# A change to a kernel

A Trainium2 kernel in raw Bass. Each change is traced through the code before it is run; then its result is given, and at the end why.

## The inputs

From the reference program:

~~~python
kernel_name = 'mk_vit_tower_d1_tok_img768_r4_f95233'
~~~

The reference program's inputs, by name, type and shape:

~~~text
x: float32 [64, 3, 96, 96]
L0_tok_proj_w: float32 [192, 768]
L0_tok_proj_b: float32 [192]
L0_tok_cls_token: float32 [1, 1, 192]
L0_tok_pos_embedding: float32 [1, 37, 192]
L0_attn_W_lin: float32 [576, 192]
L0_attn_b_lin: float32 [576]
L0_attn_conv_w: float32 [576, 1, 3]
L0_attn_conv_b: float32 [576]
L0_attn_W_out: float32 [192, 192]
L0_attn_b_out: float32 [192]
L0_attn_h_param: float32 [2, 192, 512]
L0_attn_win_b: float32 [1, 192, 1]
L0_attn_alphas: float32 [1, 192, 1]
L0_attn_Bmat: float32 [2, 1, 192, 1]
L0_ffn_weights_in: float32 [21, 192]
L0_ffn_weights_out: float32 [21, 192]
~~~

## The kernel

This version passes the check below. Parts that the changes do not touch are left out, as marked.

~~~python
from contextlib import ExitStack
import numpy as np
import concourse.bass as bass
from concourse import mybir
F32 = mybir.dt.float32
ALU = mybir.AluOpType
ACT = mybir.ActivationFunctionType
AX_X = mybir.AxisListType.X
IMAGES = 64
CHANNELS_IN, SIDE, PATCH = 3, 96, 16
PATCHES = (SIDE // PATCH) ** 2
SEQ = PATCHES + 1
HALF_ROWS = 126
ROWS = HALF_ROWS + 1
PAIR_IMAGES = 2 * HALF_ROWS // PATCHES
TILES = -(-IMAGES * PATCHES // HALF_ROWS)
TAIL_ROWS = IMAGES * PATCHES - (TILES - 1) * HALF_ROWS
D = 192
KDIM = CHANNELS_IN * PATCH * PATCH
KCH = KDIM // 128
GROUPS = 3
DG = D // GROUPS
ORDERS = 2
ZC = (ORDERS + 1) * D
ZCH = [(c, min(128, ZC - c)) for c in range(0, ZC, 128)]
EPS = 1e-5
MAXLEN = 512
NODES = 21
TREE = 31
BATCH = 4
USLOTS = 3 * BATCH
STEPS = [list(range(t, min(t + BATCH, TILES))) for t in range(0, TILES, BATCH)]
WIDE = 1 + BATCH * HALF_ROWS
SPARE_STEPS = [3]
GSEQ = GROUPS * SEQ
PITCH = 2 * SEQ
def run_words(channels):
    return (channels - 1) * PITCH + SEQ
BLK = 8
NBLK = DG // BLK
LATE = 3
HALVES = [sum(STEPS[:LATE], []), sum(STEPS[LATE:], [])]
def build(nc, xT, wproj, posb, wlinA, wlinB, convw, woutA, woutB, filt, fpar, lags, ident, wffi, wffo, out):
    ctx = ExitStack()
    with ctx:
        def sb(name, shape):
            return ctx.enter_context(nc.sbuf_tensor(name, shape, F32))
        def sem(name):
            return ctx.enter_context(nc.semaphore(name))
        bank = [ctx.enter_context(nc.psum_tensor(f"bank{i}", [128, 512], F32)) for i in range(8)]
        ident_sb = sb("ident_sb", [128, 128])
# ... lines 52 to 60 left out
        wffo_sb = sb("wffo_sb", [128, D])
# ... lines 62 to 75 left out
        ROW = (ORDERS + 1) * D
# ... lines 77 to 87 left out
        scratch = nc.dram_tensor("filter_rows", [ORDERS, D, PITCH], F32, kind="Internal").ap()
        tokens = nc.dram_tensor("token_rows", [IMAGES * PATCHES + 1, ROW], F32, kind="Internal").ap()
        toep_sb = [sb(f"toep{i}_sb", [128, DG * GSEQ]) for i in range(ORDERS)]
        toep = [m[0:GSEQ, :].rearrange("p (a b) -> p a b", b=GSEQ) for m in toep_sb]
        HALF_DG = DG // 2
        late_image = IMAGES - -(-run_words(HALF_DG) // (ORDERS * DG))
        strip1_sb = sb("strip1_sb", [GSEQ, run_words(HALF_DG)])
        STRIPS = [(0, 0, DG, toep_sb[1][0:GSEQ, 0:run_words(DG)]),
# ... lines 96 to 98 left out
        AHEAD = DG * GSEQ // (KCH * ROWS)
        def images(t):
            if t < BATCH:
                return xbuf[:, t, :]
            if t < BATCH + AHEAD:
                return toep_sb[0][:, (t - BATCH) * KCH * ROWS:(t - BATCH + 1) * KCH * ROWS]
            return xbuf[:, (t - AHEAD) % BATCH, :]
        def images_free(queue, t):
            if t >= BATCH + AHEAD:
                before = t - AHEAD - BATCH if t < AHEAD + 2 * BATCH else t - BATCH
                queue.wait_ge(tok_ready, before + 1)
        zflat = zc[:, 0].rearrange("p a b -> p (a b)")
        ytmp = [zflat[0:GSEQ, k * 512:(k + 1) * 512].rearrange("p (b d) -> p b d", d=BLK) for k in range(2)]
# ... lines 112 to 117 left out
        used = [0]
        def part(n):
            used[0] += n
            return tflat[:, used[0] - n:used[0]]
        act_ = [part(len(ts) * NODES).rearrange("p (t n) -> p t n", n=NODES) for ts in HALVES]
        sgn = [part(len(ts) * 15).rearrange("p (t n) -> p t n", n=15) for ts in HALVES]
        reach = [part(len(ts) * (TREE + 1)).rearrange("p (t n) -> p t n", n=TREE + 1) for ts in HALVES]
        coef = [part(len(ts) * (TREE + 1)).rearrange("p (t n) -> p t n", n=TREE + 1) for ts in HALVES]
        q = [part(len(ts) * 8).rearrange("p (t n) -> p t n", n=8) for ts in HALVES]
        last = [part(len(ts) * 6).rearrange("p (t n) -> p t n", n=6) for ts in HALVES]
        sums = [part(len(ts) * 2).rearrange("p (t n) -> p t n", n=2) for ts in HALVES]
        coefT = sb("coefT", [128, 2, BATCH * ROWS])
        warm = coefT[:, :, :].rearrange("p a b -> p (a b)")
        WARM_START, WARM_MOVE = 2, 4
# ... lines 132 to 182 left out
        h2_ready = sem("h2_ready")
# ... lines 184 to 187 left out
        n2_ready = sem("n2_ready")
        n2T_ready = sem("n2T_ready")
        n2T_copied = sem("n2T_copied")
        logit_ready = sem("logit_ready")
        gelu_ready = sem("gelu_ready")
        tree = sem("tree")
        coef_ready = sem("coef_ready")
        cT_ready = sem("cT_ready")
        cT_copied = sem("cT_copied")
        ffn_ready = sem("ffn_ready")
        f_copied = sem("f_copied")
        out_early = sem("out_early")
        out_ready = sem("out_ready")
        stored = sem("stored")
        BACK = {1: [0], 2: [1], 3: [2, 3]}
        BLOCKS_AT = {(1, 1): [0], (2, 0): [1], (2, 1): [2], (3, 0): [3, 4], (3, 1): [5, 6], (4, 0): [7, 8]}
        LAST = len(STEPS) - 1
        def back(g, c):
            return [STEPS[g][k] for k in BACK.get(c, []) if 0 <= g and k < len(STEPS[g])]
        def at(g, k):
            return STEPS[g][k:k + 1] if 0 <= g < len(STEPS) and k >= 0 else []
        def pairs_of(g):
            return list(range(STEPS[g][0] // 2, STEPS[g][-1] // 2 + 1))
        def order(g, k):
            return (k + 3) % len(ZCH) if g == LAST else k
        def columns(g):
            n = min(BATCH * HALF_ROWS, IMAGES * PATCHES - g * BATCH * HALF_ROWS)
            return slice(0 if g == 0 else 1, 1 + n), n // PATCHES
        def turned_in(g, c):
            return pairs_of(g)[c - 2:c - 1] if g < len(STEPS) and c >= 2 else []
        def turned_behind(t):
            p = (t - BATCH - 3) // BATCH * 2 + (t - BATCH - 3) % BATCH
            return [p] if t >= BATCH + 3 and (t - BATCH - 3) % BATCH < 2 else []
        def logits_behind(t):
            return [t // BATCH - 2] if t >= 2 * BATCH and t % BATCH == 1 else []
        PAIRS = [ts[k:k + 2] for ts in STEPS for k in range(0, len(ts), 2)]
        V_FIRST = STEPS[-1][:2], STEPS[-1][2:]
        TURNS = [list(range(s + a, min(s + b, IMAGES), 2))
                 for s in range(0, IMAGES, 2 * PAIR_IMAGES) for a, b in ((0, 8), (8, 14)) if s + a < IMAGES]
        def staged(t):
            return (spare if t // BATCH in SPARE_STEPS else stage)[0:ROWS, t % BATCH:]
        def gates(t):
            return staged(t)[:, 0, D:].rearrange("p (g a d) -> p g a d", g=GROUPS, a=ORDERS)
        def slot_free(queue, t):
            step = t // BATCH
            if step == SPARE_STEPS[0]:
                queue.wait_ge(tok_ready, TILES)
            elif step:
                p = (t - BATCH * (2 if step > SPARE_STEPS[0] else 1)) // 2
                queue.wait_ge(written[p], 16 * (2 if p == 0 else 1))
        def strips(queue, n):
            i, first, channels, dst = STRIPS[n]
            queue.wait_ge(filt_saved, 16 * 2)
            n_words = run_words(channels)
            for g in range(GROUPS):
                src = bass.AP(scratch.tensor, (i * D + g * DG + first) * PITCH, [[1, SEQ - 1], [1, n_words]])
                queue.dma_start(dst[g * SEQ:(g + 1) * SEQ - 1, :], src).then_inc(toep_in[n], 16)
            src = bass.AP(scratch.tensor, (i * D + first) * PITCH + SEQ - 1, [[DG * PITCH, GROUPS], [1, n_words]])
            queue.dma_start(dst[SEQ - 1:GSEQ:SEQ, :], src).then_inc(toep_in[n], 16)
        EARLY = LATE * BATCH // 2
        f_sb = [toep_sb[1][0:ROWS, k * 2 * D:(k + 1) * 2 * D] for k in range(EARLY)]
        def f_rows(p):
            return h[:, 2 * p:min(2 * p + 2, TILES)].rearrange("p t d -> p (t d)")
        def added(queue, p):
            if p < EARLY:
                queue.wait_ge(out_early, p + 1)
            else:
                queue.wait_ge(out_ready, p - EARLY + 1)
        DVE_SCALES = STEPS[-1][0]
        POOL_PAIR = DVE_SCALES // 2 - 1
        def to_memory(queue, t, n, rows, first, last, signal):
            dst = bass.AP(tokens.tensor, t * HALF_ROWS * ROW + first, [[ROW, rows], [HALF_ROWS * ROW, n], [1, last - first]])
            queue.dma_start(dst, staged(t)[1:1 + rows, 0:n, first:last]).then_inc(signal, 16)
        def v_back(queue, image, n, signal):
            for g in range(GROUPS):
                src = bass.AP(tokens.tensor, image * PATCHES * ROW + g * DG, [[ROW, PATCHES], [PATCHES * ROW, n], [1, DG]])
                queue.dma_start(V3[g * SEQ + 1:(g + 1) * SEQ, image:image + n], src).then_inc(signal, 16)
        def gates_back(queue, image, n, signal):
            w = ORDERS * DG
            for g in range(GROUPS):
                src = bass.AP(tokens.tensor, image * PATCHES * ROW + D + g * w, [[ROW, PATCHES], [PATCHES * ROW, n], [1, w]])
                queue.dma_start(G3[g * SEQ + 1:(g + 1) * SEQ, image:image + n].rearrange("p b a d -> p b (a d)"),
                                src).then_inc(signal, 16)
        def write_rows(queue, p):
            queue.wait_ge(gate_ready, 2 * p + 2)
            queue.wait_ge(vtok_ready, 2 * p + 2)
            to_memory(queue, 2 * p, 2, HALF_ROWS, 0, ROW, written[p])
            if p == 0:
                dst = bass.AP(tokens.tensor, IMAGES * PATCHES * ROW, [[ROW, 1], [1, ROW]])
                queue.dma_start(dst, staged(0)[0:1, 0]).then_inc(written[0], 16)
        def read_rows(queue, p, v_signal, g_signal):
            queue.wait_ge(written[p], 16 * (2 if p == 0 else 1))
            if PAIR_IMAGES * (p + 1) > late_image:
                queue.wait_ge(toep_made, 2 * GROUPS)
            v_back(queue, PAIR_IMAGES * p, PAIR_IMAGES, v_signal)
            gates_back(queue, PAIR_IMAGES * p, PAIR_IMAGES, g_signal)
        def position_zero(queue, v_signal, g_signal):
            queue.wait_ge(toep_made, 2 * GROUPS)
            w, at0 = ORDERS * DG, IMAGES * PATCHES * ROW
            for g in range(GROUPS):
                src = bass.AP(tokens.tensor, at0 + g * DG, [[ROW, 1], [0, IMAGES], [1, DG]])
                queue.dma_start(V3[g * SEQ:g * SEQ + 1], src).then_inc(v_signal, 16)
                src = bass.AP(tokens.tensor, at0 + D + g * w, [[ROW, 1], [0, IMAGES], [1, w]])
                queue.dma_start(G3[g * SEQ:g * SEQ + 1].rearrange("p b a d -> p b (a d)"), src).then_inc(g_signal, 16)
        def f_bank(p):
            return bank[(3, 0, 1, 4)[p % 4]]
        def cT_bank(g):
            return bank[5 if g % 2 else 7]
        THREE = len(ZCH) * (len(STEPS) - 2)
        def z_bank(n):
            return bank[4 + n % 2] if n < THREE else bank[(0, 5, 4)[(n - THREE) % 3]]
        def v_bank(t):
            return bank[1 if t % 2 else 7]
        def xs_bank(t):
            return bank[3 if t % 2 else 6]
        def tok_bank(t):
            return bank[t % 2 if t < 2 * BATCH else 0]
        def y_block(n):
            return bank[[0, 1, 4, 5][n % 4]][0:GSEQ, :].rearrange("p (b d) -> p b d", d=BLK)
        block = ctx.enter_context(nc.Block())
        @block.sync
        def _(sp):
            sp.dma_start(wproj_sb[:, 0:KCH // 2, :], wproj[:, 0:KCH // 2]).then_inc(w_first[0], 16)
            def load(t):
                sp.dma_start(images(t), xT[t]).then_inc(x_in[t], 16)
            load(0)
            sp.dma_start(wproj_sb[:, KCH // 2:, :], wproj[:, KCH // 2:]).then_inc(w_first[1], 16)
            sp.dma_start(posb_sb, posb).then_inc(w_pos, 16)
            for t in STEPS[0][1:]:
                load(t)
            for dst, src in ((ident_sb[:, :], ident), (wlinA_sb[:, :], wlinA), (wlinB_sb[:, :], wlinB),
                             (convw_sb[:, :, :], convw)):
                sp.dma_start(dst, src).then_inc(w_rest, 16)
            for t in range(BATCH, BATCH + AHEAD):
                load(t)
            for dst, src in ((woutA_sb[:, :], woutA), (woutB_sb[:, :], woutB),
                             (wffi_sb[:, :, :], wffi), (wffo_sb[:, :], wffo)):
                sp.dma_start(dst, src).then_inc(w_late, 16)
            sp.wait_ge(filt_step, 9)
            rows = scratch.rearrange("i r l -> r i l")
            sp.dma_start(rows[0:128], filt_sb[:, 0]).then_inc(filt_saved, 16)
            sp.dma_start(rows[128:D], filt_sb[0:64, 1]).then_inc(filt_saved, 16)
            for n in range(len(STRIPS)):
                strips(sp, n)
            for p in range(POOL_PAIR):
                write_rows(sp, p)
                if p:
                    read_rows(sp, p - 1, moved_v, moved_g)
            read_rows(sp, POOL_PAIR - 1, moved_v, moved_g)
            position_zero(sp, moved_v, moved_g)
            sp.wait_ge(vtok_ready, TILES)
            to_memory(sp, DVE_SCALES, 2, HALF_ROWS, 0, D, written_v)
            to_memory(sp, TILES - 1, 1, TAIL_ROWS, 0, D, written_v)
            sp.wait_ge(written_v, 16 * 2)
            image = DVE_SCALES // 2 * PAIR_IMAGES
            v_back(sp, image, IMAGES - image, tail_v)
            for p in range(len(PAIRS)):
                added(sp, p)
                ts = slice(2 * p, min(2 * p + 2, TILES))
                sp.dma_start(out[1:, ts, :], h[1:, ts, :]).then_inc(stored, 16)
                if p == 0:
                    zero = h[0:1, 0]
                    sp.dma_start(out[0:IMAGES, TILES, :],
                                 bass.AP(zero.tensor, zero.offset, [list(zero.ap[0]), [0, IMAGES], [1, D]])).then_inc(stored, 16)
            sp.wait_ge(stored, 16 * (len(PAIRS) + 1))
        @block.gpsimd
        def _(pool):
            for dst, src in ((filt_sb[:, :, :, :], filt), (fpar_sb[:, :, :], fpar), (lags_sb[:, :], lags)):
                pool.dma_start(dst, src).then_inc(w_filt, 16)
            nc.gpsimd.memset(neghalf[:, :], -0.5).then_inc(const_ready, 1)
            nc.gpsimd.memset(zc[:, :, :, :], 0.0).then_inc(const_ready, 1)
            nc.gpsimd.memset(ones_sb[:, :], 1.0).then_inc(const_ready, 1)
            def rsqrt(g, mv_sem, ve_sem, out_sem):
                ts = STEPS[g]
                pool.wait_ge(mv_sem, ts[-1] + 1)
                nc.gpsimd.tensor_scalar(vareps[:, 0:len(ts)], mv[:, ts[0]:ts[-1] + 1, 1], EPS, None,
                                        ALU.add).then_inc(ve_sem, 1)
                pool.wait_ge(ve_sem, g + 1)
                nc.gpsimd.tensor_tensor(rstd[:, ts[0]:ts[-1] + 1], vareps[:, 0:len(ts)], neghalf[:, 0:len(ts)],
                                        ALU.pow).then_inc(out_sem, 1)
            pool.wait_ge(const_ready, 3)
            rsqrt(0, mv_ready, ve_ready, rstd_ready)
            rsqrt(1, mv_ready, ve_ready, rstd_ready)
            rsqrt(2, mv_ready, ve_ready, rstd_ready)
            def softmax_scale(t):
                pool.wait_ge(exp_ready, 2 * t + 2)
                pool.wait_ge(rsum_ready, t + 1)
                for i in range(ORDERS):
                    s = gates(t)[:, :, i, :]
                    ins = nc.gpsimd.tensor_scalar(s, s, rsum[:, t, i:i + 1], None, ALU.mult)
                ins.then_inc(gate_ready, 1)
            for g in range(len(STEPS)):
                if STEPS[g][0] < DVE_SCALES:
                    for t in STEPS[g]:
                        if g + 3 < len(STEPS) and t == STEPS[g][len(STEPS[g + 3]) - 1]:
                            rsqrt(g + 3, mv_ready, ve_ready, rstd_ready)
                        softmax_scale(t)
            write_rows(pool, POOL_PAIR)
            read_rows(pool, POOL_PAIR, pool_v, pool_g)
            for g in range(len(STEPS)):
                rsqrt(g, mv2_ready, ve2_ready, rstd2_ready)
            for p in range(EARLY):
                pool.wait_ge(f_copied, p + 1)
                nc.gpsimd.tensor_tensor(f_rows(p), f_rows(p), f_sb[p], ALU.add).then_inc(out_early, 1)
        @block.scalar
        def _(act):
            def evac_T(src, pair, ready, copied, dstA, dstB):
                act.wait_ge(ready, pair + 1)
                half, k, n = 2 * pair // BATCH % 2, 2 * pair % BATCH, len(PAIRS[pair]) * HALF_ROWS
                lo = 1 if k else 0
                dst = slice(k * HALF_ROWS + lo, k * HALF_ROWS + 1 + n)
                nc.scalar.copy(dstA[:, half, dst], src[0:128, lo:1 + n]).then_inc(copied, 1)
                nc.scalar.copy(dstB[0:64, half, dst], src[0:64, 256 + lo:257 + n]).then_inc(copied, 1)
            act.wait_ge(w_filt, 16 * 3)
            for c in range(2):
                nc.scalar.activation(env[:, c], lags_sb[:, 0:SEQ], ACT.Exp, scale=fpar_sb[:, c, 0:1]).then_inc(env_exp, 1)
            act.wait_ge(w_rest, 16 * 4)
            act.wait_ge(const_ready, 3)
            def last_tap(g, c):
                n = len(ZCH) * g + c
                ch, (cols, _) = order(g, c), columns(g)
                m = ZCH[ch][1]
                act.wait_ge(z_ready, n + 1)
                if g >= 2 and c == 0:
                    act.wait_ge(v_ready, STEPS[g - 1][0])
                nc.scalar.activation(zc[0:m, g % 2, ch, cols], z_bank(n)[0:m, cols], ACT.Identity,
                                     bias=convw_sb[0:m, ch, 3:4], scale=convw_sb[0:m, ch, 2:3]).then_inc(tap2_ready, 1)
# ... lines 415 to 425 left out
            def exponentials(t):
                act.wait_ge(max_ready, t + 1)
                slot_free(act, t)
                for i in range(ORDERS):
                    nc.scalar.activation(
                        gates(t)[:, :, i, :],
                        xs_bank(t)[0:ROWS, i * D:(i + 1) * D].rearrange("p (g d) -> p g d", g=GROUPS),
                        ACT.Exp, bias=nmax[:, t, i:i + 1], accum_out=esum[:, t, i:i + 1]).then_inc(exp_ready, 1)
            def u_evac(p):
                evac_T(bank[2], p, uT_ready, uT_copied, uTA, uTB)
            def load(t):
                images_free(act, t)
                act.dma_start(images(t), xT[t]).then_inc(x_in[t], 16)
# ... lines 439 to 458 left out
            act.wait_ge(written_g, 16 * 2)
            act.wait_ge(toep_made, 2 * GROUPS)
            image = DVE_SCALES // 2 * PAIR_IMAGES
            gates_back(act, image, IMAGES - image, tail_g)
            def vT_evac(k):
                act.wait_ge(vT_ready, k + 1)
                s = k // 2
                if s >= 2 and k % 2 == 0:
                    act.wait_ge(o_ready, BATCH * (s - 1))
                A, B = vTA[s % 2], vTB[s % 2]
                n, first = len(TURNS[k]), 1 + k % 2 * 8 * PATCHES
                for side in range(2):
                    src = bank[k % 2][side * 64:side * 64 + 64, 0:n * GSEQ].rearrange("p (j g l) -> p g j l", g=GROUPS, l=SEQ)
                    for g, dst in enumerate((A[0:64], A[64:128], B[0:64])):
                        to = dst[:, first:first + 2 * n * PATCHES].rearrange("p (j s l) -> p s j l", s=2, l=PATCHES)[:, side]
                        nc.scalar.copy(to, src[:, g, :, 1:]).then_inc(vT_copied, 1)
                        if k == 0 and side == 0:
                            nc.scalar.copy(dst[:, 0:1], src[:, g, 0, 0:1]).then_inc(vT_copied, 1)
            def n2_evac(p):
                evac_T(bank[2], p, n2T_ready, n2T_copied, n2TA, n2TB)
            def gelu(k):
                act.wait_ge(logit_ready, k + 1)
                n = len(HALVES[k])
                logits = bank[3 if k == 0 else 6][0:ROWS, 0:n * NODES].rearrange("p (t n) -> p t n", n=NODES)
                nc.scalar.activation(act_[k], logits, ACT.Gelu).then_inc(gelu_ready, 1)
            def c_evac(g):
                act.wait_ge(cT_ready, g + 1)
                if g >= 2:
                    act.wait_ge(ffn_ready, 2 * (g - 1))
                n = len(STEPS[g]) * ROWS
                nc.scalar.copy(coefT[0:NODES, g % 2, 0:n], cT_bank(g)[0:NODES, 0:n]).then_inc(cT_copied, 1)
            vT_evac(0)
            for t in range(TILES):
                if t % 2 == 0 and t // 2 + 1 < len(TURNS):
                    vT_evac(t // 2 + 1)
                for p in turned_behind(t):
                    n2_evac(p)
                if LATE - 1 in logits_behind(t):
                    gelu(0)
            for p in range(sum(len(turned_behind(t)) for t in range(TILES)), len(PAIRS)):
                n2_evac(p)
            gelu(1)
            c_evac(0)
            for g in range(LATE):
                if g + 1 < LATE:
                    c_evac(g + 1)
                for p in pairs_of(g):
                    act.wait_ge(ffn_ready, p + 1)
                    nc.scalar.copy(f_sb[p], f_bank(p)[0:ROWS, 0:2 * D]).then_inc(f_copied, 1)
            for g in range(LATE, len(STEPS)):
                c_evac(g)
        @block.vector
        def _(dve):
            def tt(o, a, b, op):
                return nc.vector.tensor_tensor(o, a, b, op)
            nc.vector.memset(warm, 0.0).then_inc(warm_ready, 1)
            nc.vector.memset(uTB[64:128, :, :], 0.0).then_inc(ones_ready, 1)
            dve.wait_ge(ones_ready, 1)
            nc.vector.memset(uTB[64:65, :, :], 1.0).then_inc(ones_ready, 1)
            dve.wait_ge(w_pos, 16)
            tt(pos_sb[:, :, :], posb_sb[0:ROWS, :, 0], posb_sb[0:ROWS, :, 1], ALU.add).then_inc(pos_ready, 1)
            dve.wait_ge(pos_ready, 1)
            def moments(t, h_sem, st_sem, mv_sem):
                dve.wait_ge(h_sem, t + 1)
                nc.vector.bn_stats(stats[:, t % 2], h[:, t]).then_inc(st_sem, 1)
                dve.wait_ge(st_sem, t + 1)
                nc.vector.bn_aggr(mv[:, t], stats[:, t % 2]).then_inc(mv_sem, 1)
            def embed(t):
                dve.wait_ge(tok_ready, t + 1)
                tt(h[:, t], tok_bank(t)[0:ROWS, 0:D], pos_sb[:, t % 2], ALU.add).then_inc(h_ready, 1)
                moments(t, h_ready, st_ready, mv_ready)
            def normalise(ts, rstd_sem, out_sem):
                for t in ts:
                    dve.wait_ge(rstd_sem, t // BATCH + 1)
                    nc.vector.tensor_scalar(u[:, t % USLOTS], h[:, t], mv[:, t, 0:1], rstd[:, t:t + 1],
                                            ALU.subtract, ALU.mult).then_inc(out_sem, 1)
# ... lines 535 to 551 left out
            def maxima(t):
                dve.wait_ge(xs_ready, t + 1)
                nc.vector.tensor_reduce(nmax[:, t, :], xs_bank(t)[0:ROWS, 0:2 * D].rearrange("p (a d) -> p a d", a=2),
                                        AX_X, ALU.max, negate=True).then_inc(max_ready, 1)
            def v_tokens(t):
                dve.wait_ge(v_ready, t + 1)
                slot_free(dve, t)
                tt(staged(t)[:, 0, 0:D], v_bank(t)[0:ROWS, 0:D], u[:, t % USLOTS], ALU.add).then_inc(vtok_ready, 1)
            def inverse_sums(t):
                dve.wait_ge(exp_ready, 2 * t + 2)
                nc.vector.reciprocal(rsum[:, t, :], esum[:, t, :]).then_inc(rsum_ready, 1)
            f = filt_sb[:, :, :, 0:SEQ]
            done = [0]
            def step(*made):
                for ins in made:
                    ins.then_inc(filt_step, 1)
                    done[0] += 1
                dve.wait_ge(filt_step, done[0])
# ... lines 570 to 580 left out
            def filters_normed():
                dve.wait_ge(norm_all, 1)
                sums_ = bank[3][0:128, 0:ORDERS * SEQ].rearrange("p (i l) -> p i l", i=ORDERS)
                step(nc.vector.reciprocal(rnorm[:, :, 0:SEQ], sums_))
                step(*(tt(f[:, c], f[:, c], rnorm[:, :, 0:SEQ], ALU.mult) for c in range(2)))
                step(*(tt(f[:, c, :, SEQ - 1:SEQ], f[:, c, :, SEQ - 1:SEQ], fpar_sb[:, c, 2:4].unsqueeze(2), ALU.add) for c in range(2)))
# ... lines 587 to 633 left out
            for i in range(ORDERS):
                for k in range(NBLK):
# ... lines 636 to 638 left out
                    y = y_block(n)
                    tt(ytmp[n % 2], y, gate, ALU.mult).then_inc(gated, 1)
                    dve.wait_ge(gated, n + 1)
                    tt(v, v, ytmp[n % 2], ALU.add).then_inc(v_added, 1)
                    n += 1
            def residual(ts):
                for t in ts:
                    dve.wait_ge(o_ready, t + 1)
                    tt(h[:, t], bank[4 + t % 2][0:ROWS, 0:D], h[:, t], ALU.add).then_inc(h2_ready, 1)
                    moments(t, h2_ready, st2_ready, mv2_ready)
            steps = [0]
            FIRST_WALK = LATE * BATCH + BATCH + 2
            def link(ins):
                ins.then_inc(tree, 1)
                steps[0] += 1
                dve.wait_ge(tree, steps[0])
            def walk(k, part):
                ts = HALVES[k]
                a, s, r, c, qq = act_[k], sgn[k], reach[k], coef[k], q[k]
                nl = NODES - 1
                if part == 0:
                    dve.wait_ge(gelu_ready, k + 1)
                    logits = bank[3 if k == 0 else 6][0:ROWS, 0:len(ts) * NODES].rearrange("p (t n) -> p t n", n=NODES)
                    link(nc.vector.tensor_scalar(s, logits[:, :, 0:15], 0.0, None, ALU.is_gt))
                    nc.vector.tensor_copy(r[:, :, 2:3], s[:, :, 0:1])
                    nc.vector.tensor_scalar(r[:, :, 1:2], s[:, :, 0:1], -1.0, 1.0, ALU.mult, ALU.add)
                    link(tt(c[:, :, 2:3], a[:, :, 0:1], s[:, :, 0:1], ALU.mult))
                    link(tt(c[:, :, 1:2], a[:, :, 0:1], c[:, :, 2:3], ALU.subtract))
                elif part < 4:
                    lo, hi = 2 ** part - 1, 2 ** (part + 1) - 1
                    w = hi - lo
                    right = slice(2 * lo + 2, 2 * hi + 1, 2)
                    left = slice(2 * lo + 1, 2 * hi, 2)
                    tt(r[:, :, right], r[:, :, lo:hi], s[:, :, lo:hi], ALU.mult)
                    link(tt(qq[:, :, 0:w], r[:, :, lo:hi], a[:, :, lo:hi], ALU.mult))
                    tt(r[:, :, left], r[:, :, lo:hi], r[:, :, right], ALU.subtract)
                    link(tt(c[:, :, right], qq[:, :, 0:w], s[:, :, lo:hi], ALU.mult))
                    link(tt(c[:, :, left], qq[:, :, 0:w], c[:, :, right], ALU.subtract))
                elif part == 4:
                    nc.vector.tensor_reduce(sums[k][:, :, 0:1], c[:, :, nl:TREE], AX_X, ALU.add)
                    link(nc.vector.tensor_reduce(sums[k][:, :, 1:2], r[:, :, nl:TREE], AX_X, ALU.add))
                    link(nc.vector.tensor_copy(r[:, :, nl:nl + 1], sums[k][:, :, 1:2]))
                    link(tt(last[k], r[:, :, 15:NODES], a[:, :, 15:NODES], ALU.mult))
                else:
                    link(nc.vector.tensor_reduce(sums[k][:, :, 1:2], last[k], AX_X, ALU.add))
                    link(tt(sums[k][:, :, 0:1], sums[k][:, :, 0:1], sums[k][:, :, 1:2], ALU.add))
                    link(nc.vector.scalar_tensor_tensor(c[:, :, nl:nl + 1], a[:, :, nl:nl + 1], 5.0,
                                                        sums[k][:, :, 0:1], ALU.mult, ALU.add))
                    nc.vector.memset(c[:, :, 0:1], 0.0).then_inc(coef_ready, 1)
            for t in range(TILES):
                residual([t])
                if t and t % BATCH == 0:
                    g = t // BATCH - 1
                    if g >= 3:
                        dve.wait_ge(n2T_ready, STEPS[g - 3][-1] // 2 + 1)
                    normalise(STEPS[g], rstd2_ready, n2_ready)
                if t >= FIRST_WALK:
                    walk(0, t - FIRST_WALK)
            normalise(STEPS[-1], rstd2_ready, n2_ready)
            for part in range(TILES - FIRST_WALK, 6):
                walk(0, part)
            for part in range(6):
                walk(1, part)
            for p in range(EARLY, len(PAIRS)):
                dve.wait_ge(ffn_ready, p + 1)
                tt(f_rows(p), f_bank(p)[0:ROWS, 0:len(PAIRS[p]) * D], f_rows(p), ALU.add).then_inc(out_ready, 1)
        @block.tensor
        def _(pe):
            mm = nc.tensor.matmul
            def warm_up(n, width=512, into=2):
                for _ in range(n):
                    mm(bank[into][:, 0:width], warm[:, 0:128], warm[:, 0:width], start=True, stop=True)
# ... lines 711 to 724 left out
            def turn(p, src_sem, ready, copied):
                pe.wait_ge(src_sem, PAIRS[p][-1] + 1)
                if p:
                    pe.wait_ge(copied, 2 * p)
                for k in reversed(range(len(PAIRS[p]))):
                    s = u[:, PAIRS[p][k] % USLOTS, :]
                    nc.tensor.transpose(bank[2][0:128, k * HALF_ROWS:k * HALF_ROWS + ROWS], s[:, 0:128],
                                        ident_sb[0:ROWS, 0:ROWS])
                for k in reversed(range(len(PAIRS[p]))):
                    s = u[:, PAIRS[p][k] % USLOTS, :]
                    ins = nc.tensor.transpose(bank[2][0:64, 256 + k * HALF_ROWS:256 + k * HALF_ROWS + ROWS], s[:, 128:D],
                                              ident_sb[0:ROWS, 0:ROWS])
                ins.then_inc(ready, 1)
# ... lines 738 to 748 left out
            def rows_of(t):
                return slice(t % BATCH * HALF_ROWS, t % BATCH * HALF_ROWS + ROWS)
# ... lines 751 to 759 left out
            def turn_v(t):
                g = t // BATCH
                pe.wait_ge(zc_ready, len(ZCH) * g + (2 if g == LAST else len(ZCH)))
                if t >= 2:
                    pe.wait_ge(vtok_ready, t - 1)
                nc.tensor.transpose(v_bank(t)[0:ROWS, 0:128], zc[:, g % 2, 3, rows_of(t)], ident_sb[:, :])
                nc.tensor.transpose(v_bank(t)[0:ROWS, 128:D], zc[0:64, g % 2, 4, rows_of(t)],
                                    ident_sb[0:64, 0:64]).then_inc(v_ready, 1)
# ... lines 768 to 820 left out
            def v_turn(k):
                if k >= 2:
                    pe.wait_ge(vT_copied, 6 * (k - 1) + GROUPS)
                for j, image in enumerate(TURNS[k]):
                    ins = nc.tensor.transpose(bank[k % 2][0:128, j * GSEQ:(j + 1) * GSEQ],
                                              V3[:, image:image + 2, :].rearrange("p b d -> p (b d)"),
                                              ident_sb[0:GSEQ, 0:GSEQ])
                ins.then_inc(vT_ready, 1)
            def project(t):
                s, cols = t // BATCH, rows_of(t)
                pe.wait_ge(vT_copied, 6 * (t // 2 + 1 if t < TILES - 1 else len(TURNS)) + GROUPS)
                if t >= 2:
                    pe.wait_ge(h2_ready, t - 1)
                mm(bank[4 + t % 2][0:ROWS, 0:D], vTA[s % 2][:, cols], woutA_sb[:, :], start=True, stop=False)
                mm(bank[4 + t % 2][0:ROWS, 0:D], vTB[s % 2][:, cols], woutB_sb[:, :], start=False,
                   stop=True).then_inc(o_ready, 1)
            def logits(g):
                pe.wait_ge(n2T_copied, 2 * (pairs_of(g)[-1] + 1))
                half = 0 if g < LATE else 1
                for t in STEPS[g]:
                    o = (t - HALVES[half][0]) * NODES
                    dst = bank[3 if half == 0 else 6][0:ROWS, o:o + NODES]
                    c = t % BATCH * HALF_ROWS
                    mm(dst, n2TA[:, g % 2, c:c + ROWS], wffi_sb[:, 0, :], start=True, stop=False)
                    ins = mm(dst, n2TB[:, g % 2, c:c + ROWS], wffi_sb[:, 1, :], start=False, stop=True)
                if g in (LATE - 1, len(STEPS) - 1):
                    ins.then_inc(logit_ready, 1)
            def c_turn(g):
                half = 0 if g < LATE else 1
                pe.wait_ge(coef_ready, half + 1)
                if g >= 2:
                    pe.wait_ge(cT_copied, g - 1)
                for k, t in enumerate(STEPS[g]):
                    ins = nc.tensor.transpose(cT_bank(g)[0:NODES, k * ROWS:(k + 1) * ROWS],
                                              coef[half][:, t - HALVES[half][0], 0:NODES], ident_sb[0:ROWS, 0:ROWS])
                ins.then_inc(cT_ready, 1)
            def tree_out(g):
                pe.wait_ge(cT_copied, g + 1)
                for k, p in enumerate(pairs_of(g)):
                    if p >= 4:
                        if p - 4 < EARLY:
                            pe.wait_ge(f_copied, p - 3)
                        else:
                            pe.wait_ge(out_ready, p - 3 - EARLY)
                    for m in range(len(PAIRS[p])):
                        ins = mm(f_bank(p)[0:ROWS, m * D:(m + 1) * D],
                                 coefT[:, g % 2, (2 * k + m) * ROWS:(2 * k + m + 1) * ROWS],
                                 wffo_sb[:, :], start=True, stop=True)
                    ins.then_inc(ffn_ready, 1)
            turned = 0
            v_turn(0)
# ... lines 872 to 877 left out
                    turned += 1
                for g in logits_behind(t):
                    logits(g)
            for g in range(TILES // BATCH - 1, len(STEPS)):
                for p in pairs_of(g):
                    if p >= turned:
                        warm_up(1, 256, into=7)
                        turn(p, n2_ready, n2T_ready, n2T_copied)
                warm_up(1, 256, into=7)
                logits(g)
            for lot in (range(LATE), range(LATE, len(STEPS))):
                c_turn(lot[0])
                for g in lot:
                    if g + 1 in lot:
                        c_turn(g + 1)
                    tree_out(g)
_SHAPE_OUT = [ROWS, TILES + 1, D]
def _laid_out(i):
    a = {k: np.asarray(v) for k, v in i.items()}
    side = SIDE // PATCH
    f = np.float32
    p = a["x"].reshape(IMAGES, CHANNELS_IN, side, PATCH, side, PATCH).transpose(0, 2, 4, 1, 3, 5)
    x = np.zeros((TILES, ROWS, KDIM), f)
    flat = np.zeros((TILES * HALF_ROWS, KDIM), f)
    flat[:IMAGES * PATCHES] = p.reshape(IMAGES * PATCHES, KDIM)
    x[:, 1:] = flat.reshape(TILES, HALF_ROWS, KDIM)
    xT = x.reshape(TILES, ROWS, KCH, 128).transpose(0, 3, 2, 1).reshape(TILES, 128, KCH * ROWS)
    wproj = a["L0_tok_proj_w"].T.reshape(KCH, 128, D).transpose(1, 0, 2)
    posb = np.zeros((128, 2, 2, D), f)
    where = 1 + np.arange(2 * HALF_ROWS).reshape(2, HALF_ROWS).T % PATCHES
    posb[1:ROWS, :, 0], posb[1:ROWS, :, 1] = a["L0_tok_pos_embedding"][0][where], a["L0_tok_proj_b"]
    posb[0, :, 0], posb[0, :, 1] = a["L0_tok_pos_embedding"][0, 0], a["L0_tok_cls_token"][0, 0]
    wl = a["L0_attn_W_lin"].T
    wlinB = np.zeros((128, ZC), f)
    wlinB[:64], wlinB[64] = wl[128:], a["L0_attn_b_lin"]
    cw = np.zeros((len(ZCH) * 128, 6), f)
    cw[:ZC, 0:3], cw[:ZC, 3] = a["L0_attn_conv_w"][:, 0], a["L0_attn_conv_b"]
    cw[:, 4], cw[:, 5] = cw[:, 1], cw[:, 0]
    convw = cw.reshape(len(ZCH), 128, 6).transpose(1, 0, 2)
    wo = a["L0_attn_W_out"].T
    woutB = np.zeros((128, D), f)
    woutB[:64], woutB[64] = wo[128:], a["L0_attn_b_out"]
    filt = np.zeros((2 * 128, ORDERS, PITCH), f)
    filt[:D, :, 0:SEQ] = a["L0_attn_h_param"][:, :, :SEQ].transpose(1, 0, 2)[:, :, ::-1]
    fpar = np.zeros((2 * 128, 4), f)
    fpar[:D, 0], fpar[:D, 1] = a["L0_attn_alphas"].reshape(D), a["L0_attn_win_b"].reshape(D)
    fpar[:D, 2:4] = a["L0_attn_Bmat"].reshape(ORDERS, D).T
    lags = np.zeros((128, SEQ + GROUPS), f)
    lags[:, :SEQ] = (np.arange(SEQ, dtype=f) / f(MAXLEN - 1)).astype(f)[::-1]
    lags[:GSEQ, SEQ:] = np.arange(GSEQ)[:, None] // SEQ == np.arange(GROUPS)
    wi = np.zeros((256, NODES), f)
    wi[:D] = a["L0_ffn_weights_in"].T
    wffi = wi.reshape(2, 128, NODES).transpose(1, 0, 2)
    return dict(xT=xT, wproj=wproj, posb=posb, wlinA=wl[:128], wlinB=wlinB, convw=convw,
                woutA=wo[:128], woutB=woutB,
                filt=filt.reshape(2, 128, ORDERS, PITCH).transpose(1, 0, 2, 3),
                fpar=fpar.reshape(2, 128, 4).transpose(1, 0, 2), lags=lags, ident=np.eye(128, dtype=f), wffi=wffi,
                wffo=np.concatenate([a["L0_ffn_weights_out"], np.zeros((128 - NODES, D), f)]))
def kernel(**inputs):
# ... lines 937 to 940 left out
    for name, a in _laid_out(inputs).items():
        a = np.ascontiguousarray(a)
        arrays[f"in_{name}"] = a
        args.append(nc.dram_tensor(f"in_{name}", a.shape, F32, kind="ExternalInput").ap())
    out = nc.dram_tensor("out_rows", _SHAPE_OUT, F32, kind="ExternalOutput").ap()
# ... lines 946 to 951 left out
~~~

## The check

Each version is built for the chip and then run in the instruction-level simulator with its race detector on. The run must end, and the outputs must be finite and agree with the reference within bounds. A version can fail by a data race, a semaphore race, a deadlock, NaN or inf, wrong values, a read of memory that it has not written, or a refusal by the build. The simulator fills memory that was never written with NaN and refuses most reads of bytes that still belong to an earlier tile.

## Change 1, to the kernel above

~~~diff
--- before.py
+++ after.py
@@ -38,8 +38,9 @@
     return (channels - 1) * PITCH + SEQ
 BLK = 8
 NBLK = DG // BLK
-LATE = 3
-HALVES = [sum(STEPS[:LATE], []), sum(STEPS[LATE:], [])]
+LOTS = [[0, 1], [2, 3], [4]]
+LOT_TILES = [sum((STEPS[g] for g in lot), []) for lot in LOTS]
+LOT_OF = [k for k, lot in enumerate(LOTS) for _ in lot]
 def build(nc, xT, wproj, posb, wlinA, wlinB, convw, woutA, woutB, filt, fpar, lags, ident, wffi, wffo, out):
     ctx = ExitStack()
     with ctx:
@@ -119,13 +120,11 @@
         def part(n):
             used[0] += n
             return tflat[:, used[0] - n:used[0]]
-        act_ = [part(len(ts) * NODES).rearrange("p (t n) -> p t n", n=NODES) for ts in HALVES]
-        sgn = [part(len(ts) * 15).rearrange("p (t n) -> p t n", n=15) for ts in HALVES]
-        reach = [part(len(ts) * (TREE + 1)).rearrange("p (t n) -> p t n", n=TREE + 1) for ts in HALVES]
-        coef = [part(len(ts) * (TREE + 1)).rearrange("p (t n) -> p t n", n=TREE + 1) for ts in HALVES]
-        q = [part(len(ts) * 8).rearrange("p (t n) -> p t n", n=8) for ts in HALVES]
-        last = [part(len(ts) * 6).rearrange("p (t n) -> p t n", n=6) for ts in HALVES]
-        sums = [part(len(ts) * 2).rearrange("p (t n) -> p t n", n=2) for ts in HALVES]
+        SHARES = TREE + TREE - 15
+        act_ = [part(len(ts) * NODES).rearrange("p (t n) -> p t n", n=NODES) for ts in LOT_TILES]
+        reach = [part(len(ts) * TREE).rearrange("p (t n) -> p t n", n=TREE) for ts in LOT_TILES]
+        coef = [part(len(ts) * SHARES).rearrange("p (t n) -> p t n", n=SHARES) for ts in LOT_TILES]
+        stay = [part(len(ts)).rearrange("p (t n) -> p t n", n=1) for ts in LOT_TILES]
         coefT = sb("coefT", [128, 2, BATCH * ROWS])
         warm = coefT[:, :, :].rearrange("p a b -> p (a b)")
         WARM_START, WARM_MOVE = 2, 4
@@ -195,7 +194,7 @@
         cT_ready = sem("cT_ready")
         cT_copied = sem("cT_copied")
         ffn_ready = sem("ffn_ready")
-        f_copied = sem("f_copied")
+        signs_ready = sem("signs_ready")
         out_early = sem("out_early")
         out_ready = sem("out_ready")
         stored = sem("stored")
@@ -244,8 +243,7 @@
                 queue.dma_start(dst[g * SEQ:(g + 1) * SEQ - 1, :], src).then_inc(toep_in[n], 16)
             src = bass.AP(scratch.tensor, (i * D + first) * PITCH + SEQ - 1, [[DG * PITCH, GROUPS], [1, n_words]])
             queue.dma_start(dst[SEQ - 1:GSEQ:SEQ, :], src).then_inc(toep_in[n], 16)
-        EARLY = LATE * BATCH // 2
-        f_sb = [toep_sb[1][0:ROWS, k * 2 * D:(k + 1) * 2 * D] for k in range(EARLY)]
+        EARLY = len(LOT_TILES[0]) // 2
         def f_rows(p):
             return h[:, 2 * p:min(2 * p + 2, TILES)].rearrange("p t d -> p (t d)")
         def added(queue, p):
@@ -290,7 +288,12 @@
                 src = bass.AP(tokens.tensor, at0 + D + g * w, [[ROW, 1], [0, IMAGES], [1, w]])
                 queue.dma_start(G3[g * SEQ:g * SEQ + 1].rearrange("p b a d -> p b (a d)"), src).then_inc(g_signal, 16)
         def f_bank(p):
-            return bank[(3, 0, 1, 4)[p % 4]]
+            return bank[(0, 1, 4)[p % 3]]
+        def logit_bank(k):
+            return bank[6 if k == 1 else 3]
+        def logits_of(k):
+            n = len(LOT_TILES[k])
+            return logit_bank(k)[0:ROWS, 0:n * NODES].rearrange("p (t n) -> p t n", n=NODES)
         def cT_bank(g):
             return bank[5 if g % 2 else 7]
         THREE = len(ZCH) * (len(STEPS) - 2)
@@ -386,9 +389,6 @@
             read_rows(pool, POOL_PAIR, pool_v, pool_g)
             for g in range(len(STEPS)):
                 rsqrt(g, mv2_ready, ve2_ready, rstd2_ready)
-            for p in range(EARLY):
-                pool.wait_ge(f_copied, p + 1)
-                nc.gpsimd.tensor_tensor(f_rows(p), f_rows(p), f_sb[p], ALU.add).then_inc(out_early, 1)
         @block.scalar
         def _(act):
             def evac_T(src, pair, ready, copied, dstA, dstB):
@@ -477,10 +477,8 @@
             def n2_evac(p):
                 evac_T(bank[2], p, n2T_ready, n2T_copied, n2TA, n2TB)
             def gelu(k):
-                act.wait_ge(logit_ready, k + 1)
-                n = len(HALVES[k])
-                logits = bank[3 if k == 0 else 6][0:ROWS, 0:n * NODES].rearrange("p (t n) -> p t n", n=NODES)
-                nc.scalar.activation(act_[k], logits, ACT.Gelu).then_inc(gelu_ready, 1)
+                act.wait_ge(signs_ready, 2 * (k + 1))
+                nc.scalar.activation(act_[k], logits_of(k), ACT.Gelu).then_inc(gelu_ready, 1)
             def c_evac(g):
                 act.wait_ge(cT_ready, g + 1)
                 if g >= 2:
@@ -493,19 +491,23 @@
                     vT_evac(t // 2 + 1)
                 for p in turned_behind(t):
                     n2_evac(p)
-                if LATE - 1 in logits_behind(t):
+                if t == TILES - 3:
                     gelu(0)
-            for p in range(sum(len(turned_behind(t)) for t in range(TILES)), len(PAIRS)):
-                n2_evac(p)
-            gelu(1)
-            c_evac(0)
-            for g in range(LATE):
-                if g + 1 < LATE:
-                    c_evac(g + 1)
+            def rows_out(g):
                 for p in pairs_of(g):
                     act.wait_ge(ffn_ready, p + 1)
-                    nc.scalar.copy(f_sb[p], f_bank(p)[0:ROWS, 0:2 * D]).then_inc(f_copied, 1)
-            for g in range(LATE, len(STEPS)):
+                    nc.scalar.copy(f_rows(p), f_bank(p)[0:ROWS, 0:2 * D]).then_inc(out_early, 1)
+            n2_evac(6)
+            c_evac(0)
+            n2_evac(7)
+            c_evac(1)
+            n2_evac(8)
+            gelu(1)
+            n2_evac(9)
+            rows_out(0)
+            gelu(2)
+            rows_out(1)
+            for g in (2, 3, 4):
                 c_evac(g)
         @block.vector
         def _(dve):
@@ -647,44 +649,42 @@
                     tt(h[:, t], bank[4 + t % 2][0:ROWS, 0:D], h[:, t], ALU.add).then_inc(h2_ready, 1)
                     moments(t, h2_ready, st2_ready, mv2_ready)
             steps = [0]
-            FIRST_WALK = LATE * BATCH + BATCH + 2
-            def link(ins):
-                ins.then_inc(tree, 1)
-                steps[0] += 1
+            FIRST_WALK = TILES - 4
+            def link(*made):
+                for ins in made:
+                    ins.then_inc(tree, 1)
+                    steps[0] += 1
                 dve.wait_ge(tree, steps[0])
             def walk(k, part):
-                ts = HALVES[k]
-                a, s, r, c, qq = act_[k], sgn[k], reach[k], coef[k], q[k]
-                nl = NODES - 1
+                n, nl = len(LOT_TILES[k]), NODES - 1
+                a, r, c = act_[k], reach[k], coef[k]
+                def halves(m, lo, hi):
+                    return m[:, :, lo:hi].rearrange("p t (m s) -> p t m s", s=2)
+                def twice(m, lo, hi):
+                    return m[:, :, lo:hi].unsqueeze(3).broadcast_to([ROWS, n, hi - lo, 2])
+                def level(lo):
+                    to = halves(r, 2 * lo + 1, 4 * lo + 3)
+                    return tt(to, to, twice(r, lo, 2 * lo + 1), ALU.mult)
                 if part == 0:
+                    dve.wait_ge(logit_ready, k + 1)
+                    inner = logits_of(k)[:, :, 0:15]
+                    nc.vector.tensor_scalar(r[:, :, 2:TREE:2], inner, 0.0, None, ALU.is_gt).then_inc(signs_ready, 1)
+                    nc.vector.tensor_scalar(r[:, :, 1:TREE:2], inner, 0.0, None, ALU.is_le).then_inc(signs_ready, 1)
+                    dve.wait_ge(signs_ready, 2 * (k + 1))
+                    link(level(1))
+                elif part == 1:
+                    link(level(3), nc.vector.memset(c[:, :, 0:1], 0.0))
+                    link(level(7))
+                elif part == 2:
                     dve.wait_ge(gelu_ready, k + 1)
-                    logits = bank[3 if k == 0 else 6][0:ROWS, 0:len(ts) * NODES].rearrange("p (t n) -> p t n", n=NODES)
-                    link(nc.vector.tensor_scalar(s, logits[:, :, 0:15], 0.0, None, ALU.is_gt))
-                    nc.vector.tensor_copy(r[:, :, 2:3], s[:, :, 0:1])
-                    nc.vector.tensor_scalar(r[:, :, 1:2], s[:, :, 0:1], -1.0, 1.0, ALU.mult, ALU.add)
-                    link(tt(c[:, :, 2:3], a[:, :, 0:1], s[:, :, 0:1], ALU.mult))
-                    link(tt(c[:, :, 1:2], a[:, :, 0:1], c[:, :, 2:3], ALU.subtract))
-                elif part < 4:
-                    lo, hi = 2 ** part - 1, 2 ** (part + 1) - 1
-                    w = hi - lo
-                    right = slice(2 * lo + 2, 2 * hi + 1, 2)
-                    left = slice(2 * lo + 1, 2 * hi, 2)
-                    tt(r[:, :, right], r[:, :, lo:hi], s[:, :, lo:hi], ALU.mult)
-                    link(tt(qq[:, :, 0:w], r[:, :, lo:hi], a[:, :, lo:hi], ALU.mult))
-                    tt(r[:, :, left], r[:, :, lo:hi], r[:, :, right], ALU.subtract)
-                    link(tt(c[:, :, right], qq[:, :, 0:w], s[:, :, lo:hi], ALU.mult))
-                    link(tt(c[:, :, left], qq[:, :, 0:w], c[:, :, right], ALU.subtract))
-                elif part == 4:
-                    nc.vector.tensor_reduce(sums[k][:, :, 0:1], c[:, :, nl:TREE], AX_X, ALU.add)
-                    link(nc.vector.tensor_reduce(sums[k][:, :, 1:2], r[:, :, nl:TREE], AX_X, ALU.add))
-                    link(nc.vector.tensor_copy(r[:, :, nl:nl + 1], sums[k][:, :, 1:2]))
-                    link(tt(last[k], r[:, :, 15:NODES], a[:, :, 15:NODES], ALU.mult))
+                    link(tt(halves(c, 1, TREE), halves(r, 1, TREE), twice(a, 0, 15), ALU.mult),
+                         tt(c[:, :, TREE:TREE + nl - 15], r[:, :, 15:nl], a[:, :, 15:nl], ALU.mult),
+                         tt(c[:, :, TREE + nl - 15:SHARES], r[:, :, nl:TREE],
+                            a[:, :, nl:NODES].broadcast_to([ROWS, n, TREE - nl]), ALU.mult))
                 else:
-                    link(nc.vector.tensor_reduce(sums[k][:, :, 1:2], last[k], AX_X, ALU.add))
-                    link(tt(sums[k][:, :, 0:1], sums[k][:, :, 0:1], sums[k][:, :, 1:2], ALU.add))
-                    link(nc.vector.scalar_tensor_tensor(c[:, :, nl:nl + 1], a[:, :, nl:nl + 1], 5.0,
-                                                        sums[k][:, :, 0:1], ALU.mult, ALU.add))
-                    nc.vector.memset(c[:, :, 0:1], 0.0).then_inc(coef_ready, 1)
+                    link(nc.vector.tensor_reduce(stay[k], c[:, :, nl:SHARES], AX_X, ALU.add))
+                    nc.vector.scalar_tensor_tensor(c[:, :, nl:nl + 1], a[:, :, nl:nl + 1], 5.0,
+                                                   stay[k], ALU.mult, ALU.add).then_inc(coef_ready, 1)
             for t in range(TILES):
                 residual([t])
                 if t and t % BATCH == 0:
@@ -692,13 +692,13 @@
                     if g >= 3:
                         dve.wait_ge(n2T_ready, STEPS[g - 3][-1] // 2 + 1)
                     normalise(STEPS[g], rstd2_ready, n2_ready)
-                if t >= FIRST_WALK:
+                if FIRST_WALK <= t < TILES - 1:
                     walk(0, t - FIRST_WALK)
             normalise(STEPS[-1], rstd2_ready, n2_ready)
-            for part in range(TILES - FIRST_WALK, 6):
-                walk(0, part)
-            for part in range(6):
-                walk(1, part)
+            walk(0, 3)
+            for k in (1, 2):
+                for part in range(4):
+                    walk(k, part)
             for p in range(EARLY, len(PAIRS)):
                 dve.wait_ge(ffn_ready, p + 1)
                 tt(f_rows(p), f_bank(p)[0:ROWS, 0:len(PAIRS[p]) * D], f_rows(p), ALU.add).then_inc(out_ready, 1)
@@ -836,36 +836,40 @@
                    stop=True).then_inc(o_ready, 1)
             def logits(g):
                 pe.wait_ge(n2T_copied, 2 * (pairs_of(g)[-1] + 1))
-                half = 0 if g < LATE else 1
+                k = LOT_OF[g]
+                if k == 2:
+                    pe.wait_ge(coef_ready, 1)
                 for t in STEPS[g]:
-                    o = (t - HALVES[half][0]) * NODES
-                    dst = bank[3 if half == 0 else 6][0:ROWS, o:o + NODES]
+                    o = (t - LOT_TILES[k][0]) * NODES
+                    dst = logit_bank(k)[0:ROWS, o:o + NODES]
                     c = t % BATCH * HALF_ROWS
                     mm(dst, n2TA[:, g % 2, c:c + ROWS], wffi_sb[:, 0, :], start=True, stop=False)
                     ins = mm(dst, n2TB[:, g % 2, c:c + ROWS], wffi_sb[:, 1, :], start=False, stop=True)
-                if g in (LATE - 1, len(STEPS) - 1):
+                if g == LOTS[k][-1]:
                     ins.then_inc(logit_ready, 1)
             def c_turn(g):
-                half = 0 if g < LATE else 1
-                pe.wait_ge(coef_ready, half + 1)
+                lot = LOT_OF[g]
+                pe.wait_ge(coef_ready, lot + 1)
+                pe.wait_ge(h2_ready, TILES)
                 if g >= 2:
                     pe.wait_ge(cT_copied, g - 1)
                 for k, t in enumerate(STEPS[g]):
                     ins = nc.tensor.transpose(cT_bank(g)[0:NODES, k * ROWS:(k + 1) * ROWS],
-                                              coef[half][:, t - HALVES[half][0], 0:NODES], ident_sb[0:ROWS, 0:ROWS])
+                                              coef[lot][:, t - LOT_TILES[lot][0], 0:NODES], ident_sb[0:ROWS, 0:ROWS])
                 ins.then_inc(cT_ready, 1)
             def tree_out(g):
                 pe.wait_ge(cT_copied, g + 1)
                 for k, p in enumerate(pairs_of(g)):
-                    if p >= 4:
-                        if p - 4 < EARLY:
-                            pe.wait_ge(f_copied, p - 3)
-                        else:
-                            pe.wait_ge(out_ready, p - 3 - EARLY)
-                    for m in range(len(PAIRS[p])):
+                    if p >= 3:
+                        before = p - 3
+                        added(pe, before)
+                    for m, t in enumerate(PAIRS[p]):
                         ins = mm(f_bank(p)[0:ROWS, m * D:(m + 1) * D],
                                  coefT[:, g % 2, (2 * k + m) * ROWS:(2 * k + m + 1) * ROWS],
-                                 wffo_sb[:, :], start=True, stop=True)
+                                 wffo_sb[:, :], start=True, stop=p >= EARLY)
+                        if p < EARLY:
+                            ins = mm(f_bank(p)[0:ROWS, m * D:(m + 1) * D], ident_sb[0:ROWS, 0:ROWS], h[:, t, :],
+                                     start=False, stop=True)
                     ins.then_inc(ffn_ready, 1)
             turned = 0
             v_turn(0)
@@ -878,19 +882,24 @@
                     turned += 1
                 for g in logits_behind(t):
                     logits(g)
-            for g in range(TILES // BATCH - 1, len(STEPS)):
-                for p in pairs_of(g):
-                    if p >= turned:
-                        warm_up(1, 256, into=7)
-                        turn(p, n2_ready, n2T_ready, n2T_copied)
-                warm_up(1, 256, into=7)
-                logits(g)
-            for lot in (range(LATE), range(LATE, len(STEPS))):
-                c_turn(lot[0])
-                for g in lot:
-                    if g + 1 in lot:
-                        c_turn(g + 1)
-                    tree_out(g)
+            def n2_turn(p):
+                turn(p, n2_ready, n2T_ready, n2T_copied)
+            n2_turn(6)
+            c_turn(0)
+            n2_turn(7)
+            c_turn(1)
+            n2_turn(8)
+            logits(3)
+            tree_out(0)
+            n2_turn(9)
+            logits(4)
+            tree_out(1)
+            c_turn(2)
+            c_turn(3)
+            tree_out(2)
+            c_turn(4)
+            tree_out(3)
+            tree_out(4)
 _SHAPE_OUT = [ROWS, TILES + 1, D]
 def _laid_out(i):
     a = {k: np.asarray(v) for k, v in i.items()}
~~~

### Trace

**1. Hunks in diff order.**
- Constants: `LATE`/`HALVES` become `LOTS`, `LOT_TILES`, `LOT_OF`.
- Scratch carved from `tflat`: `sgn`, `q`, `last`, `sums` go. `reach` has width 31, `coef` `SHARES`, `stay` 1.
- Semaphore `f_copied` goes and `signs_ready` comes.
- `EARLY` changes, `f_sb` goes. `f_bank` rotates over banks 0, 1, 4. `logit_bank` is 3, 6, 3.
- Pool: the final adds are removed.
- ACT: `gelu` waits for `signs_ready`, `rows_out` writes `h`, and the tail order is new.
- DVE: new `link`, `walk` and walk schedule.
- PE: `logits`, `c_turn`, `tree_out` and tail order. An identity matmul of `h` is added.

**2. Numbers.** 64·36 = 2304 rows over 126 gives `TILES` = 19. Steps are 0-3, 4-7, 8-11, 12-15, 16-18, with ten pairs. Lots are tiles 0-7, 8-15, 16-18. `LOT_OF` = [0,0,1,1,2] and `EARLY` = 4. Scratch per tile is 21+31+47+1 = 100 words, 1900 in all, against 116·19 = 2204 before. Parts are taken from offset 0, so the new range lies inside the old one. Where `tflat` lies is left out.

**3. Is the tree arithmetic the same?** Part 0 writes r[2,4..30] = (logit > 0) and r[1,3..29] = (logit <= 0), 15 elements each from `inner`. `level(1)` multiplies r[3:7] by r[1:3], each doubled; `level(3)` does 7:15 by 3:7; `level(7)` does 15:31 by 7:15. Children of node i are 2i+1 and 2i+2, so the pairs match. Part 2 sets c[1:31] = r[1:31]·a[parent], as the old `right`/`left` products did. c[31:36] = r[15:20]·a[15:20]. c[36:47] is 11 wide, and so is r[20:31] with a[20] broadcast. The sum over c[20:47] equals old `sums` 0 plus old `sums` 1. c[20] = 5·a[20] + stay and c[0] = 0. The values agree.

**4. Are the operands legal?** `level` and the first product have free dims (n, w, 2), three per operand. The Trainium skill's scalar-operand page gives the tensor-tensor layout as three 3-D patterns, and its SBUF page carries partitions separately, so three free dims fit. In-place `to` uses the same pattern for input and output. PSUM appears as one input of `tensor_scalar` only. `broadcast_to([ROWS, ...])` fits because `act_` already matched a `[0:ROWS]` view in the activation.

**5. Same-engine dependencies on DVE.** Signs are followed by `dve.wait_ge(signs_ready, 2 * (k + 1))` before `level(1)`. Each level is linked before the next. `link(*made)` adds one per instruction and waits for the total. Its three products write disjoint columns. The reduce into `stay` is linked before c[20] is rewritten. The memset of c[0] is in an earlier link. All closed.

**6. DVE walk schedule against logits.** `FIRST_WALK` = 15, so parts 0, 1, 2 fall at t = 15, 16, 17 and part 3 after the last `normalise`. `logits_behind` gives logits 0, 1, 2 at t = 9, 13, 17. `logits(1)` raises `logit_ready` to 1; it needs `n2T_copied` 8, from pair 3 at t = 12. `gelu(0)` on ACT at t = 16 follows `n2_evac(5)` and waits for signs 2 from DVE t = 15. Pair 5 needs `n2_ready` 12, produced at DVE t = 12. DVE t = 17 waits for gelu 1. No cycle.

**7. Did the old late walk protect `u`?** The last `normalise` writes slots 16%12..18%12 = 4, 5, 6, read before by turns of pairs 2 and 3. The old gelu wait implied pairs 0-5 turned. Now `dve.wait_ge(logit_ready, k + 1)` at t = 15 implies `n2T_copied` 8, hence pairs 0-3 turned. Enough for slots 4-6.

**8. Logit banks.** Bank 3: DVE reads both signs, then ACT reads after `signs_ready` 2, so these two engines do not overlap, as the PSUM page of the Trainium skill demands for one bank. Lot 2 reuses bank 3 behind `pe.wait_ge(coef_ready, 1)`, which follows DVE's gelu wait. Bank 6 gets logits 2 and 3 and is read only after `logit_ready` 2. Three increments in all match waits 1, 2, 3.

**9. Tail order as a run.** PE: turn 6, c_turn 0, turn 7, c_turn 1, turn 8, logits 3, tree 0, turn 9, logits 4, tree 1. ACT: evac 6, c_evac 0, evac 7, c_evac 1, evac 8, gelu 1, evac 9, rows 0, gelu 2, rows 1, c_evac 2-4.
- turn 7 needs copied 14, turn 8 needs 16, turn 9 needs 18; each comes from an ACT item already reachable.
- gelu 1 needs signs 4, which need `logit_ready` 2 from PE before tree 0.
- evac 9 needs turn 9, which follows tree 0; tree 0 needs only `cT_copied` 1.
- tree 1's pair 3 needs `out_early` 1 from rows 0, after evac 9.
- gelu 2 needs signs 6, needing logits 4 (before tree 1) and DVE lot 1, which needs gelu 2nd count.
- c_turn 2 and 3 need `coef_ready` 2 and `cT_copied` 1, 2; tree 2 needs c_evac 2 with `ffn_ready` 2 and `out_early` 2, 3.
- c_turn 4 needs coef 3 and copied 3. Pair 6 needs `out_early` 4; pairs 7, 8, 9 need `out_ready` 1, 2, 3 from DVE pairs 4, 5, 6.
No wait points backwards.

**10. Output banks.** Pairs 0..9 take banks 0,1,4,0,1,4,0,1,4,0. `added(pe, p - 3)` releases exactly the previous user. First use of bank 4 by pair 2 and bank 5 by c_turn 1 collide with residual reads unless ordered; `pe.wait_ge(h2_ready, TILES)` closes both. Banks 0 and 1 were read by `vT_evac`; the last project waits for `vT_copied` 6·9+3. cT banks 7 and 5 are reused behind `cT_copied` g−1. PE writes nothing more to bank 7 in the printed tail between.

**11. Accumulation.** For p < 4: start=True matmul of coefT, then start=False identity matmul on the same columns. The second half's start clears the bank's bits only after the first half is complete, so no partial sum is lost. p ≥ 4 stops at once and DVE adds `h`. `ident_sb[0:127,0:127]` and `h[:, t, :]` both have K = 127. `h` for tiles 0-7 is final by the `h2_ready` wait.

**12. ACT writing `h`.** `nc.scalar.copy(f_rows(p), ...)` overwrites what PE just read; `ffn_ready` sits on the last matmul of the pair. DVE's readings of those tiles precede `coef_ready` 1, which PE waited for. SP stores after `out_early` p+1, in one ACT order. Four increments match `EARLY`.

**13. `coefT` and `n2T`.** Warm-ups read coefT, but all precede c_turn 0 on PE, so c_evac 0 is behind them. Rows 21-127 stay at the memset zero. c_evac 2, 3, 4 wait for `ffn_ready` 2, 4, 6. n2_evac 6 and 8 reuse halves 1 and 0 after logits 1 and 2, ordered by the turn's increment.

**14. Earlier use of `tflat`.** DVE now writes it at t = 15 rather than 18. Its backing and the waits that freed it are in left-out lines. The printed lines show no live reader, but this stays a small residue.

**15. Forecast.** No printed access is left open. The riskiest new access is ACT's overwrite of `h` beside PE's identity matmul, closed by `act.wait_ge(ffn_ready, p + 1)`. The remaining doubt is the earlier start of the scratch. A pass is expected.

Verdict before the run: it passes the check (chance of passing: 86 in 100).

### Result

The version passed the check.

## Why change 1 passed

A near version failed with a data race:

~~~text
PsumBankConflict: PSUM bank conflict (core 0): DVE READ(bank3) and the earlier Activation READ(bank3) both use PSUM bank 3, partitions 0-31, and nothing orders them: the earlier instruction is Activation instruction #165 and engine DVE is only synchronized with Activation instructions through #164.
Prior Instruction I-609 : ACT Activation wait:S[logit_ready]>=1 out=[dt.float32@toep0_sb_set:[[7104, 127], [1, 168]]] in=[dt.float32@bank3_set:[[512, 127], [1, 168]], 0, 1, 0] func=ActivationFunctionType.Gelu  update:S[gelu_ready]++1
[cut]
~~~

From that version to this one:

~~~diff
--- before.py
+++ after.py
@@ -195,4 +195,5 @@
         cT_copied = sem("cT_copied")
         ffn_ready = sem("ffn_ready")
+        signs_ready = sem("signs_ready")
         out_early = sem("out_early")
         out_ready = sem("out_ready")
@@ -477,5 +478,5 @@
                 evac_T(bank[2], p, n2T_ready, n2T_copied, n2TA, n2TB)
             def gelu(k):
-                act.wait_ge(logit_ready, k + 1)
+                act.wait_ge(signs_ready, 2 * (k + 1))
                 nc.scalar.activation(act_[k], logits_of(k), ACT.Gelu).then_inc(gelu_ready, 1)
             def c_evac(g):
@@ -491,5 +492,5 @@
                 for p in turned_behind(t):
                     n2_evac(p)
-                if LOTS[0][-1] in logits_behind(t):
+                if t == TILES - 3:
                     gelu(0)
             def rows_out(g):
@@ -668,6 +669,7 @@
                     dve.wait_ge(logit_ready, k + 1)
                     inner = logits_of(k)[:, :, 0:15]
-                    link(nc.vector.tensor_scalar(r[:, :, 2:TREE:2], inner, 0.0, None, ALU.is_gt),
-                         nc.vector.tensor_scalar(r[:, :, 1:TREE:2], inner, 0.0, None, ALU.is_le))
+                    nc.vector.tensor_scalar(r[:, :, 2:TREE:2], inner, 0.0, None, ALU.is_gt).then_inc(signs_ready, 1)
+                    nc.vector.tensor_scalar(r[:, :, 1:TREE:2], inner, 0.0, None, ALU.is_le).then_inc(signs_ready, 1)
+                    dve.wait_ge(signs_ready, 2 * (k + 1))
                     link(level(1))
                 elif part == 1:
~~~

Bank 3's first-lot logits have two readers on different engines, before the change as after it. DVE reads them for the sign tests, and ACT reads them in `gelu(0)`. The kernel before the change ordered the two by DVE's `gelu_ready` wait in part 0; the change moves that wait to part 2, behind the sign tests, so the order has to come from elsewhere.

In the near version both sides waited only on the PE's increment: `act.wait_ge(logit_ready, k + 1)` on ACT and `dve.wait_ge(logit_ready, k + 1)` on DVE. The message prints the ACT side, I-609: it waits for `logit_ready` at 1, and its input is 168 words of bank 3, which is 8 tiles times `NODES` = 21. The DVE instruction's operands are cut, so it is likely one of the two `tensor_scalar` sign tests.

In the passing version each sign test carries `.then_inc(signs_ready, 1)` and ACT holds `act.wait_ge(signs_ready, 2 * (k + 1))`. Gelu of lot k therefore starts only after both DVE reads of that lot are complete. DVE's later `gelu_ready` wait guards `act_`, not these earlier reads.

The rule is in the message, which names two reads as a bank conflict. The PSUM page of the Trainium skill agrees: two engines on one bank and quadrant collide, reads against reads included.

Lot 2 writes bank 3 again behind `pe.wait_ge(coef_ready, 1)`. That count follows DVE's wait for gelu 0, so both old readers are finished.

`if t == TILES - 3` puts gelu 0 at ACT's t = 16, while DVE makes its signs at t = 15.

On a chip. No chip run of this version is shown, and a pass in the simulator leaves that open.

The trace in hindsight. Step 8 decided it: it names bank 3, the two readers and the `signs_ready` order, which is exactly what the near version lacked. Recounted: 19 tiles, 100 scratch words per tile against 116, pair banks 0,1,4,0,1,4,0,1,4,0, nine turns giving 6·9+3 = 57.

Step 14 left the backing of `tflat` open. The near message places the gelu output in `toep0_sb_set`, and the clean run settles the earlier DVE writes for the simulator. Step 13's warm-ups and step 10's last `project` rest partly on the left-out lines of the PE loop, as does step 6's PE order. Step 15 ranked ACT's overwrite of `h` as riskiest; the near run shows the bank 3 read pair was the more fragile place.

To carry over. When a change lets a second engine read a PSUM bank that another engine also reads, check that one read waits on the other's completion; a shared wait on the producer does not order the two readers.
